# A change to a kernel

A Trainium2 kernel in raw Bass. Each change is traced through the code before it is run; then its result is given, and at the end why.

## The inputs

The reference program's inputs, by name, type and shape:

~~~text
x: float32 [32, 128, 128]
ctx_1024: float32 [32, 77, 128]
mask_BxSxS2_ik0: int32 [32, 128, 77]
mask_1x1xSxS2_ik0: int32 [1, 1, 128, 77]
L0_xattn_Wq: float32 [128, 1024]
L0_xattn_Wk: float32 [128, 1024]
L0_xattn_Wv: float32 [128, 1024]
L0_xattn_Wo: float32 [1024, 128]
L0_ffn_kernel: float32 [128, 128]
L0_ffn_bias: float32 [128]
L0_ffn_a: float32 [128, 16]
L0_ffn_b: float32 [16, 128]
L1_xattn_Wq_w: float32 [128, 128]
L1_xattn_Wq_b: float32 [128]
L1_xattn_Wk_w: float32 [128, 128]
L1_xattn_Wk_b: float32 [128]
L1_xattn_Wv_w: float32 [128, 128]
L1_xattn_Wv_b: float32 [128]
L1_xattn_Wo_w: float32 [128, 128]
L1_xattn_Wo_b: float32 [128]
L1_ffn_w_gate: float32 [512, 128]
L1_ffn_w_up: float32 [512, 128]
L1_ffn_w_down: float32 [128, 512]
~~~

## The kernel

This version passes the check below. Parts that the changes do not touch are left out, as marked.

~~~python
from contextlib import ExitStack
import numpy as np
import concourse.bass as bass
from concourse import mybir
ALU = mybir.AluOpType
ACT = mybir.ActivationFunctionType
F32 = mybir.dt.float32
BF16 = mybir.dt.bfloat16
F32R = mybir.dt.float32r
I32 = mybir.dt.int32
AX = mybir.AxisListType.X
R_ADD = bass.bass_isa.ReduceOp.add
R_MAX = bass.bass_isa.ReduceOp.max
B, S, D, KL = 32, 128, 128, 77
PAIRS = B // 2
H0, DK0 = 16, 64
H1, DK1 = 16, 8
TILES = H0 * DK0 // 128
# ... lines 19 to 22 left out
CROW = 96
FOLD = CROW + H0
KP = 80
KM, KR = 64, 13
RPAD = 16
def constants():
# ... lines 29 to 47 left out
    rows = np.arange(128)
    blk = (rows[:, None] // DK1 % 8 == np.arange(8)[None, :]).astype(np.float32)
    half = (rows[:, None] // 64 == np.arange(2)[None, :]).astype(np.float32)
# ... lines 51 to 56 left out
class Steps:
    def __init__(self, engine, sem):
        self.engine, self.sem, self.n, self.base = engine, sem, 0, 0
    def did(self, instruction):
        self.n += 1
        return instruction.then_inc(self.sem, 1)
    def wait(self):
        self.engine.wait_ge(self.sem, self.base + self.n)
    def link(self, instruction):
        self.did(instruction)
        self.wait()
    def enter(self, i, first, per):
        self.before, self.per = self.n, per
# ... lines 70 to 73 left out
def later_weights(nc, ctx, t):
    sb = lambda name, shape, dt: ctx.enter_context(nc.sbuf_tensor(name, shape, dt))
    row = lambda name: t[name].rearrange("(a d) -> a d", a=1).broadcast_to([S, D])
    t["f0"] = dict(w=sb("f0_w", [D, D], F32), lora_a=sb("f0_lora_a", [D, 16], F32),
# ... lines 78 to 84 stand in the diff
    f0, a1, f1 = t["f0"], t["a1"], t["f1"]
    t["later_loads"] = (
        (f0["w"][:], t["Wf0"]), (f0["lora_a"][:], t["la"]), (f0["lora_b"][:], t["lb"]), (f0["bias"][:, 0, :], row("bf0")),
# ... lines 88 to 94 stand in the diff
    t["later_all"] = 16 * len(t["later_loads"])
class FfnWeights:
    def __init__(self, nc, ctx, t):
        sb = lambda name, shape, dt: ctx.enter_context(nc.sbuf_tensor("f0_" + name, shape, dt))
# ... lines 99 to 101 left out
        self.row_max, self.step_max, self.lora_turned, self.lora_sbuf, self.lora_done, self.ready = (
            ctx.enter_context(nc.semaphore("f0_" + n))
            for n in ("row_max", "step_max", "lora_turned", "lora_sbuf", "lora_done", "w_ready"))
    def pool(self, pool):
        pool.wait_ge(self.row_max, 1)
        self.nc.gpsimd.partition_all_reduce(self.step[:, 0:1], self.w_max[:], 128, R_MAX).then_inc(self.step_max, 1)
    def dve(self, dve, steps, bank):
        vector, w, step = self.nc.vector, self.t["f0"]["w"], self.step
        dve.wait_ge(self.t["later_in"], self.t["later_all"])
        vector.tensor_reduce(self.w_max[:], w[:], AX, ALU.max, apply_absolute_value=True).then_inc(self.row_max, 1)
# ... lines 112 to 118 left out
        vector.tensor_copy(self.lora_aT[:], bank[0:16, 0:D]).then_inc(self.lora_sbuf, 1)
        dve.wait_ge(self.lora_done, 1)
        vector.tensor_tensor(w[:], bank[:, D:2 * D], w[:], ALU.add).then_inc(self.ready, 1)
    def pe(self, pe, bank):
        tensor, f0 = self.nc.tensor, self.t["f0"]
        pe.wait_ge(self.t["later_in"], self.t["later_all"])
        tensor.transpose(bank[0:16, 0:D], f0["lora_a"][:], self.t["ident"][:]).then_inc(self.lora_turned, 1)
        pe.wait_ge(self.lora_sbuf, 1)
        tensor.matmul(bank[:, D:2 * D], self.lora_aT[:], f0["lora_b"][:], start=True, stop=True).then_inc(self.lora_done, 1)
class Layer1Start:
    def __init__(self, nc, ctx, t):
        sb = lambda name, shape, dt: ctx.enter_context(nc.sbuf_tensor("s1_" + name, shape, dt))
        sem = lambda name: ctx.enter_context(nc.semaphore("s1_" + name))
# ... lines 132 to 134 left out
        self.kept, self.kept_row = sb("kept", [S, 1], F32), sb("kept_row", [S, S], F32)
        self.st6, self.mv = sb("st6", [S, 2, 6], F32), sb("mv", [S, 2, 2], F32)
        self.var, self.rstd = sb("var", [S, 2], F32), sb("rstd", [S, 2], F32)
        self.xhat = sb("xhat", [S, 2, D], F32)
        self.masks_ready, self.stats_ready, self.rstd_ready, self.xhat_ready, self.bias_added, self.turned = (
            sem(n) for n in ("masks_ready", "stats_ready", "rstd_ready", "xhat_ready", "bias_added", "turned"))
# ... lines 141 to 145 left out
        steps.link(vector.tensor_scalar(am[:, 0:KL], self.t["a1"]["mask"][:], 0.0, MASKED, ALU.is_equal, ALU.mult))
# ... lines 147 to 150 left out
        vector.tensor_scalar(self.kept_row[:], self.t["ident"][:], 0.0, kept[:, 0:1], ALU.mult, ALU.add).then_inc(
            self.masks_ready, 1)
    def statistics(self, steps, p):
# ... lines 154 to 162 left out
    def deviation(self, pool, p):
        pool.wait_ge(self.stats_ready, p + 1)
        self.nc.gpsimd.tensor_tensor(self.rstd[:], self.var[:], self.t["minus_half"][:, 0:2], ALU.pow).then_inc(
            self.rstd_ready, 1)
    def rows(self, dve, steps, p):
        dve.wait_ge(self.rstd_ready, p + 1)
        dve.wait_ge(self.turned, p)
        for j in range(2):
            last = self.nc.vector.tensor_scalar(self.xhat[:, j, :], self.t["x"][:, 2 * p + j, :], self.mv[:, j, 0:1],
                                                self.rstd[:, j:j + 1], ALU.subtract, ALU.mult)
            if j == 0:
                steps.did(last)
        last.then_inc(self.xhat_ready, 1)
# ... lines 176 to 178 left out
        rows = self.t["x"][:, bass.ds(2 * p, 2), :]
        self.nc.gpsimd.tensor_tensor(rows, rows, bias[:].broadcast_to([S, 2, D]), ALU.add).then_inc(self.bias_added, 1)
class LastFfnFront:
    G = 4
    def __init__(self, nc, ctx, t):
        sb = lambda name, shape, dt: ctx.enter_context(nc.sbuf_tensor("f1_" + name, shape, dt))
        sem = lambda name: ctx.enter_context(nc.semaphore("f1_" + name))
        G, NC = self.G, FF // 128
# ... lines 187 to 194 left out
        self.xhat = sb("xhat", [S, G, D], F32)
# ... lines 196 to 217 left out
    def weight_steps(self, dve, steps):
        vector = self.nc.vector
        dve.wait_ge(self.w_means, 1)
        steps.link(vector.tensor_scalar(self.w_mean[:], self.w_mean[:], 1.0 / (FF * D), 1e-5, ALU.mult, ALU.max))
        steps.did(vector.tensor_scalar(self.down_step[:], self.w_mean[:, 2:3], 1.0 / 127.0, None, ALU.mult))
        steps.link(vector.reciprocal(self.w_inv[:], self.w_mean[:]))
    def quantise_weight(self, steps, n):
        vector, w = self.nc.vector, self.w_in[n]
        steps.link(vector.tensor_scalar(w[:], w[:], self.w_inv[:, n:n + 1], MAGIC, ALU.mult, ALU.add))
        steps.link(vector.tensor_scalar(w[:], w[:], MAGIC, 1.0, ALU.subtract, ALU.min))
        vector.tensor_scalar(self.w_q[n][:], w[:], -1.0, None, ALU.max).then_inc(self.w_quant, 1)
    def turn_weight(self, pe, n, bank):
        pe.wait_ge(self.w_quant, n + 1)
        pe.wait_ge(self.w_ready, n)
        for c in range(FF // 128):
            last = self.nc.tensor.transpose(bank[:].bitcast(BF16)[:, 128 * c:128 * c + 128], self.w_q[n][:, c, :],
                                            self.t["identb"][:])
        last.then_inc(self.w_turned, 1)
    def copy_weight(self, act, n, bank):
        act.wait_ge(self.w_turned, n + 1)
        self.nc.scalar.copy(self.wT[n][:], bank[:].bitcast(BF16)[:, 0:FF].rearrange("p (c d) -> p c d", d=128)).then_inc(
            self.w_ready, 1)
# ... lines 240 to 255 left out
    def normalised_rows(self, pool, steps, g):
        G, gpsimd, xhat = self.G, self.nc.gpsimd, self.xhat
        steps.wait()
        steps.link(gpsimd.tensor_tensor(xhat[:], self.t["x"][:, bass.ds(G * g, G), :],
                                        self.mv[:, :, 0:1].broadcast_to([S, G, D]), ALU.subtract))
        gpsimd.tensor_tensor(xhat[:], xhat[:], self.rstd[:].broadcast_to([S, G, D]), ALU.mult).then_inc(self.xhat_ready, 1)
# ... lines 262 to 278 left out
def layer0_attention(nc, ctx, t):
    sb = lambda name, shape, dt: ctx.enter_context(nc.sbuf_tensor("a0_" + name, shape, dt))
    sem = lambda name: ctx.enter_context(nc.semaphore("a0_" + name))
    x = t["x"]
    wq, wk, wv = (sb(n, [128, 1024], F32) for n in ("wq", "wk", "wv"))
    wo = sb("wo", [128, TILES, D], F32)
    rope = sb("rope", [128, 4, S], F32)
    fold_w = sb("fold_w", [FOLD, H0, KL], BF16)
    ctx_in = [sb(f"ctx_in{i}", [KL, 2, D], F32) for i in range(2)]
    mask_in = [sb(f"mask_in{i}", [S, 2, KL], I32) for i in range(2)]
    am = [sb(f"am{i}", [S, 2, FOLD], BF16) for i in range(2)]
    xhat = sb("xhat", [S, 2, D], F32)
    wq_hi, wq_lo, wv_hi, wv_lo = (sb(n, [128, 1024], F32R) for n in ("wq_hi", "wq_lo", "wv_hi", "wv_lo"))
    xT_hi, xT_lo = sb("xT_hi", [D, 2 * S], F32R), sb("xT_lo", [D, 2 * S], F32R)
    ctxT = sb("ctxT", [D, 2 * KL], F32)
    ctxT_hi, ctxT_lo = ([sb(f"ctxT_{n}{i}", [D, 2 * KL], F32R) for i in range(2)] for n in ("hi", "lo"))
# ... lines 295 to 303 left out
    fold = sb("fold", [FOLD, S], BF16)
    probs = sb("probs", [KL, H0, S], F32)
    rec = sb("rec", [S, H0, 1], F32)
    out_n = sb("out_n", [S, H0, DK0], F32)
# ... lines 308 to 314 left out
    bank = t["bank"]
    pa, ps, po = bank[0:2], bank[2:5], bank[5:8]
# ... lines 317 to 319 left out
    setup = sem("setup")
    stats_ready, rstd_ready, xhat_ready = sem("stats_ready"), sem("rstd_ready"), sem("xhat_ready")
    a_full, a_free = [sem(f"a_full{i}") for i in range(2)], [sem(f"a_free{i}") for i in range(2)]
    s_full, s_free = [sem(f"s_full{i}") for i in range(3)], [sem(f"s_free{i}") for i in range(3)]
    values_full, normalised, turned_full, turned_in, out_full, out_added = (
        sem(n) for n in ("values_full", "normalised", "turned_full", "turned_in", "out_full", "out_added"))
    roped, k_roped, cast_done, half_done = sem("roped"), sem("k_roped"), sem("cast_done"), sem("half_done")
    weights_split, values_split, hi_ready, ctx_ready = (sem(n) for n in ("weights_split", "values_split", "hi_ready", "ctx_ready"))
    dve_step, pool_step = sem("dve_step"), sem("pool_step")
    X_CHUNKS = 8
    TURN, Q_TASK, K_TASK, V_TASK = (0, -1), ((0, 0), (1, 0), (0, 1), (0, 2)), ((1, 2), (0, 3), (1, 3)), ((1, 1), (0, 4), (1, 4), (1, 5))
# ... lines 331 to 346 left out
    def pairs_loop(engine, slot, steps=None, per=0):
# ... lines 348 to 362 left out
    def more_pre(p):
        return not isinstance(p, int) or p + 2 < PAIRS
# ... lines 365 to 367 left out
        rows = slice(B // X_CHUNKS * i, B // X_CHUNKS * (i + 1))
# ... lines 369 to 396 left out
        steps = Steps(pool, pool_step)
# ... lines 398 to 402 left out
        def pre(p):
            pool.wait_ge(stats_ready, p + 1)
            nc.gpsimd.tensor_tensor(rstd[:], var[:], t["minus_half"][:, 0:2], ALU.pow).then_inc(rstd_ready, 1)
# ... lines 406 to 443 left out
        steps = Steps(dve, dve_step)
# ... lines 445 to 516 left out
        def residual(b):
            dve.wait_ge(out_full, b + 1)
            nc.vector.tensor_tensor(x[:, b, :], po[2][:, 0:D], x[:, b, :], ALU.add).then_inc(out_added, 1)
# ... lines 520 to 590 left out
        def values_in(p, P, v):
            bk = V_TASK[v][0]
            act.wait_ge(a_full[bk], a_count(p, V_TASK[v]) + 1)
            nc.scalar.copy(vs[P][:, v // 2, 8 * (v % 2):8 * (v % 2) + 8, 0:DK0],
                           pa[bk][0:KL, :].rearrange("p (h d) -> p h d", d=DK0)).then_inc(a_free[bk], 1)
# ... lines 596 to 598 left out
        def cast_keys(p, P, k):
            act.wait_ge(k_roped, 3 * p + k + 1)
            lo, hi = K_GROUPS[k]
            nc.scalar.copy(kb[P][:, lo:hi], kr[P][:, lo:hi]).then_inc(cast_done, 1)
        def fold_in(b):
            act.wait_ge(s_full[0], FOLD_COUNT(b) + 1)
            nc.scalar.copy(fold[:], ps[0][:].bitcast(BF16)[0:FOLD, 0:S]).then_inc(s_free[0], 1)
        def exps(b, gs):
            for g in gs:
                act.wait_ge(s_full[ST_BANK[g]], ST_COUNT[g](b) + 1)
                nc.scalar.activation(probs[:, 4 * g:4 * g + 4, :],
                                     ps[ST_BANK[g]][0:KL, :].rearrange("p (h s) -> p h s", s=S),
                                     ACT.Exp).then_inc(s_free[ST_BANK[g]], 1)
# ... lines 612 to 674 left out
                nc.tensor.transpose(pa[0][:, j * S:(j + 1) * S], xhat[:, j, :], t["ident"][:])
# ... lines 676 to 712 left out
                nc.tensor.matmul(ps[bk][:, 0:n * KL].rearrange("p (h k) -> p h k", k=KL), t["identb"][:],
                                 am[P][:, j:j + 1, 0:KL].broadcast_to([S, n, KL]), start=True, stop=False,
                                 skip_group_check=True)
# ... lines 716 to 726 left out
        def turn_maxima(b, P, j):
            pe.wait_ge(s_free[1], SM_COUNT[0](b) + 1)
            pe.wait_ge(s_free[2], SM_COUNT[1](b) + 1)
            pe.wait_ge(s_free[0], FOLD_COUNT(b))
            nc.tensor.transpose(ps[0][:].bitcast(BF16)[0:FOLD, 0:S], am[P][:, j, :], t["identb"][:]).then_inc(s_full[0], 1)
# ... lines 732 to 767 left out
        def out_projection(b):
            for i in range(TILES):
                if i % 4 == 0:
                    pe.wait_ge(turned_in, 2 * b + i // 4 + 1)
                last = nc.tensor.matmul(po[2][:, 0:D], oTn[:, i, :], wo[:, i, :], start=i == 0, stop=i == TILES - 1)
            last.then_inc(out_full, 1)
# ... lines 774 to 837 left out
def layer1_attention(nc, ctx, t):
    sb = lambda name, shape, dt: ctx.enter_context(nc.sbuf_tensor("a1_" + name, shape, dt))
    sem = lambda name: ctx.enter_context(nc.semaphore("a1_" + name))
    x, bank = t["x"], t["bank"]
    wq, wk, wv, wo, bq, bk, bv, bo, fold_w, blocks = (
        t["a1"][n] for n in ("wq", "wk", "wv", "wo", "bq", "bk", "bv", "bo", "fold_w", "blocks"))
    start = t["start"]
    am, ampad, kept_row, masks_ready = start.am, start.ampad, start.kept_row, start.masks_ready
    kept_all = sb("kept_all", [128, 2, S], F32)
    ctx_in = [sb(f"ctx_in{i}", [KL, 2, D], F32) for i in range(2)]
    st6, mv = sb("st6", [S, 2, 6], F32), sb("mv", [S, 2, 2], F32)
    var, rstd = sb("var", [S, 2], F32), sb("rstd", [S, 2], F32)
    xhat = sb("xhat", [S, 2, D], F32)
    w0, bias0, ffn_ready = t["f0"]["w"], t["f0"]["bias"], t["ffn_weights"].ready
    f_xT = sb("f_xT", [D, 2, S], F32)
    xT, ctxT = sb("xT", [D, 2 * S], F32), sb("ctxT", [D, 2 * KL], F32)
    ctx2 = sb("ctx2", [D, 2, 2, KM], F32)
    ctx8 = sb("ctx8", [D, 2, 8, RPAD], F32)
    q1 = [sb(f"q1_{i}", [D, 2, S], F32) for i in range(2)]
    q1b = [sb(f"q1b{i}", [D, 2, S], BF16) for i in range(2)]
    k1 = sb("k1", [D, 2, KL], F32)
    keys = [sb(f"keys{i}", [D, 2, 5 * 128], F32) for i in range(2)]
    keysb = [sb(f"keysb{i}", [D, 2, 5 * 128], BF16) for i in range(2)]
    vtmp = sb("vtmp", [128, 2, 2, D], F32)
    vals = [sb(f"vals{i}", [128, 2, 2, H1, DK1 + 1], F32) for i in range(2)]
    max_m, max_r = sb("max_m", [S, H1], F32), sb("max_r", [S, H1], F32)
    row_max = sb("row_max", [S, H1], BF16)
    fold = sb("fold", [FOLD, S], BF16)
    probs = sb("probs", [128, 10, S], F32)
    rec = sb("rec", [S, H1, 1], F32)
# ... lines 868 to 884 stand in the diff
    def pairs_loop(engine, slot, steps=None, per=0):
        for p in (0, 1):
            for j in range(2):
                slot(2 * p + j, p, p % 2, j, True)
# ... lines 889 to 899 left out
    def more_pre(p):
        return not (isinstance(p, int) and p + 2 >= PAIRS)
    def last_pairs(p, n):
        return isinstance(p, int) and p == PAIRS - n
    def spread(engine, P, j):
# ... lines 905 to 912 left out
    front = t["front"]
    block = ctx.enter_context(nc.Block())
    @block.sync
    def _(sp):
        def load(p, P):
# ... lines 918 to 924 stand in the diff
        pairs_loop(sp, slot)
    @block.gpsimd
    def _(pool):
        steps = Steps(pool, pool_step)
        for i in range(2):
            nc.gpsimd.memset(keys[i][:, :, 512:].rearrange("p j (h k) -> p j h k", k=RPAD)[:, :, :, KR:], 0.0).then_inc(setup, 1)
        nc.gpsimd.memset(ctx8[:], 0.0).then_inc(setup, 1)
        pool.wait_ge(setup, 3)
        for i in range(2):
            for j in range(2):
                nc.gpsimd.tensor_copy(vals[i][:, j, 0, :, DK1:].rearrange("p (t e) a -> p t (e a)", e=2),
# ... lines 936 to 951 stand in the diff
                steps.did(nc.gpsimd.tensor_tensor(
                    vals[P][:, j, 0, :, 0:DK1].rearrange("p (t e) d -> p t e d", e=2),
                    vtmp[:, j, 0, :].rearrange("p (t e d) -> p t e d", e=2, d=DK1),
                    HALF.rearrange("p (a e b) -> p a e b", a=1, b=1).broadcast_to([128, 8, 2, DK1]), ALU.mult))
                last = nc.gpsimd.tensor_tensor(
                    vals[P][:, j, 1, :, 0:DK1].rearrange("p (r h) d -> p r h d", r=2),
                    vtmp[:, j, 1, :].rearrange("p (r h d) -> p r h d", r=2, d=DK1),
                    EIGHTH.rearrange("p (a h b) -> p a h b", a=1, b=1).broadcast_to([128, 2, 8, DK1]), ALU.mult)
                last.then_inc(vals_ready, 1)
# ... lines 961 to 980 stand in the diff
                front.inverse_deviation(pool, steps, 0)
                front.normalised_rows(pool, steps, 0)
        pairs_loop(pool, slot, steps, 4)
        front.round_rows(pool, steps, 0)
    @block.vector
    def _(dve):
        steps = Steps(dve, dve_step)
# ... lines 988 to 994 stand in the diff
            dve.wait_ge(f_done, p + 1)
            for j in range(2):
                steps.did(nc.vector.bn_stats(st6[:, j, :], x[:, 2 * p + j, :]))
            steps.wait()
            steps.did(nc.vector.memset(var[:], EPS))
            for j in range(2):
                steps.did(nc.vector.bn_aggr(mv[:, j, :], st6[:, j, :]))
            steps.wait()
# ... lines 1003 to 1051 stand in the diff
            rows = x[:, bass.ds(2 * p, 2), :]
            nc.vector.tensor_tensor(rows, pm[:, 0:2 * D].rearrange("p (j d) -> p j d", d=D), rows, ALU.add).then_inc(f_done, 1)
        start.statistics(steps, 1)
        ffn_residual(0)
        statistics(0)
# ... lines 1057 to 1142 stand in the diff
            act.wait_ge(start.turned, p + 1)
            act.wait_ge(f_product, p)
            nc.scalar.copy(f_xT[:], pm[:, 0:2 * S].rearrange("p (j s) -> p j s", s=S)).then_inc(f_xT_ready, 1)
# ... lines 1146 to 1252 stand in the diff
            for tile in range(8):
# ... lines 1254 to 1282 stand in the diff
        def ffn_project(p):
            pe.wait_ge(f_xT_ready, p + 1)
            for j in range(2):
                last = nc.tensor.matmul(pm[:, j * D:(j + 1) * D], f_xT[:, j, :], w0[:], start=True, stop=True)
            last.then_inc(f_product, 1)
        pe.wait_ge(ffn_ready, 1)
# ... lines 1289 to 1331 stand in the diff
    sb = lambda name, shape, dt: ctx.enter_context(nc.sbuf_tensor("f1_" + name, shape, dt))
    sem = lambda name: ctx.enter_context(nc.semaphore("f1_" + name))
    x, bank = t["x"], t["bank"]
    G = 4
    TURNS, UNITS = B // G, B // 2
    NC = FF // 128
    front = t["front"]
# ... lines 1339 to 1349 left out
    dve_step, pool_step, xqT_ready = sem("dve_step"), sem("pool_step"), sem("xqT_ready")
    gate_full, up_full, silu_ready, h_free, hid_scaled, ht_ready, h_turned, hqT_ready, y_full, y_free = (
        sem(n) for n in ("gate_full", "up_full", "silu_ready", "h_free", "hid_scaled", "ht_ready", "h_turned",
                         "hqT_ready", "y_full", "y_free"))
    pX, pH, pG, pU, pY = bank[0], bank[1:3], bank[3:5], bank[5:7], bank[7]
    def units_loop(engine, slot, steps=None, per=0):
# ... lines 1356 to 1385 left out
        steps = Steps(pool, pool_step)
# ... lines 1387 to 1399 left out
        steps = Steps(dve, dve_step)
# ... lines 1401 to 1418 left out
        def residual(u, h, e):
            nc.vector.scalar_tensor_tensor(x[:, 2 * u + e, :], pY[:, D * e:D * e + D], d_step[h][:, e:e + 1],
                                           x[:, 2 * u + e, :], ALU.mult, ALU.add).then_inc(y_free, 1)
# ... lines 1422 to 1488 left out
        def rows(g):
            pe.wait_ge(xt_ready, g + 1)
            pe.wait_ge(xqT_ready, g)
            for j in range(G):
                last = nc.tensor.transpose(pX[:, S * j:S * j + S], xt[:, j, :], t["ident"][:])
            last.then_inc(x_turned, 1)
# ... lines 1495 to 1508 left out
                    last = nc.tensor.transpose(pH[e][:, S * c:S * c + S], ht[:, e, S * c:S * c + S], t["ident"][:])
# ... lines 1510 to 1534 left out
def build(nc, t):
    with ExitStack() as top:
        sb = lambda name, shape, dt: top.enter_context(nc.sbuf_tensor(name, shape, dt))
        t["x"] = sb("x_all", [S, B, D], F32)
        t["ident"] = sb("ident", [128, 128], F32)
        t["identb"] = sb("identb", [128, 128], BF16)
        t["minus_half"] = sb("minus_half", [S, 4], F32)
        single = [top.enter_context(nc.psum_tensor(f"bank{i}", [128, 512], F32)) for i in range(5)]
        t["bank56"] = top.enter_context(nc.psum_tensor("bank56", [128, 1024], F32))
# ... lines 1544 to 1576 left out
~~~

## The check

Each version is built for the chip and then run in the instruction-level simulator with its race detector on. The run must end, and the outputs must be finite and agree with the reference within bounds. A version can fail by a data race, a semaphore race, a deadlock, NaN or inf, wrong values, a read of memory that it has not written, or a refusal by the build. The simulator fills memory that was never written with NaN and refuses most reads of bytes that still belong to an earlier tile.

## Change 1, to the kernel above

~~~diff
--- before.py
+++ after.py
@@ -78,7 +78,7 @@
                    lora_b=sb("f0_lora_b", [16, D], F32), bias=sb("f0_bias", [S, 1, D], F32))
     t["a1"] = dict({n: sb("a1_" + n, [D, D], F32) for n in ("wq", "wk", "wv", "wo")},
                    bq=sb("a1_bq", [D, 1], F32), bk=sb("a1_bk", [D, 1], F32),
-                   bv=sb("a1_bv", [S, 1, D], F32), bo=sb("a1_bo", [S, 1, D], F32),
+                   bv=sb("a1_bv", [D, 1], F32), bo=sb("a1_bo", [S, 1, D], F32),
                    fold_w=sb("a1_fold_w", [FOLD, 10, 128], BF16), blocks=sb("a1_blocks", [128, 18], F32),
                    mask=sb("a1_mask", [S, KL], I32))
     t["f1"] = [sb("f1_" + n, [128, FF // 128, 128], F32) for n in ("wg_in", "wu_in", "wd_in")]
@@ -88,7 +88,7 @@
         (a1["mask"][:], t["mask1"][0, 0]), (a1["blocks"][:], t["c_blocks"]), (a1["fold_w"][:], t["c_fold1"]),
         (a1["wq"][:], t["Wq1"]), (a1["wk"][:], t["Wk1"]), (a1["wv"][:], t["Wv1"]), (a1["wo"][:], t["Wo1"]),
         (a1["bq"][:], t["bq1"].rearrange("(d a) -> d a", a=1)), (a1["bk"][:], t["bk1"].rearrange("(d a) -> d a", a=1)),
-        (a1["bv"][:, 0, :], row("bv1")), (a1["bo"][:, 0, :], row("bo1")),
+        (a1["bv"][:], t["bv1"].rearrange("(d a) -> d a", a=1)), (a1["bo"][:, 0, :], row("bo1")),
         (f1[0][:], t["Wg"].rearrange("(c p) d -> p c d", p=128)), (f1[1][:], t["Wu"].rearrange("(c p) d -> p c d", p=128)),
         (f1[2][:], t["Wd"].rearrange("d (c p) -> d c p", p=128)))
     t["later_in"] = ctx.enter_context(nc.semaphore("later_in"))
@@ -868,17 +868,22 @@
     out_n = sb("out_n", [S, H1, DK1], F32)
     outT = sb("outT", [D, S], F32)
     inputs_in = [sem(f"inputs_in{i}") for i in range(2)]
-    setup, mask_turned, kept_turned, fold_set = (sem(n) for n in ("setup", "mask_turned", "kept_turned", "fold_set"))
+    setup, mask_turned, kept_turned, bias_product, fold_set = (
+        sem(n) for n in ("setup", "mask_turned", "kept_turned", "bias_product", "fold_set"))
     stats_ready, rstd_ready, xhat_ready, bias_added = (sem(n) for n in ("stats_ready", "rstd_ready", "xhat_ready", "bias_added"))
-    a_full, a_free = [sem(f"a_full{i}") for i in range(2)], [sem(f"a_free{i}") for i in range(2)]
-    s_full, s_free = [sem(f"s_full{i}") for i in range(3)], [sem(f"s_free{i}") for i in range(3)]
+    a_turned, qk_full, values_full = sem("a_turned"), sem("qk_full"), sem("values_full")
+    turned_in, q_ready, k_ready, vals_in = sem("turned_in"), sem("q_ready"), sem("k_ready"), sem("vals_in")
+    x_full, s_full, s_free = ([sem(f"{n}{i}") for i in range(3)] for n in ("x_full", "s_full", "s_free"))
     m_full, fold_ready, maxima_ready, half_done = sem("m_full"), sem("fold_ready"), sem("maxima_ready"), sem("half_done")
-    qk_ready, vals_in, vals_ready = sem("qk_ready"), sem("vals_in"), sem("vals_ready")
+    vals_ready = sem("vals_ready")
     keys_ready, cast_done = [sem(f"keys_ready{j}") for j in range(2)], [sem(f"cast_done{j}") for j in range(2)]
     o_full, o_free = [sem(f"o_full{i}") for i in range(2)], [sem(f"o_free{i}") for i in range(2)]
     dve_step, pool_step = sem("dve_step"), sem("pool_step")
     f_xT_ready, f_product, f_done = (sem(n) for n in ("f_xT_ready", "f_product", "f_done"))
-    pa, ps, po, pm = bank[0:2], bank[2:5], bank[5:7], bank[7]
+    pa, px, ps, pr, po, pm = bank[0], bank[1:3], bank[3:5], bank[6], bank[5], bank[7]
+    SCORES = (ps[0][:], ps[1][:], pr[:, 256:512])
+    TURNED, PROJECTED = po[:, 256:256 + S], po[:, 384:384 + D]
+    MAXIMA = pm[:].bitcast(BF16)[0:H1, 512:512 + S]
     HALVES = (slice(0, S // 2), slice(S // 2, S))
     BLK, HALF, EIGHTH = (blocks[:, 0:8], blocks[:, 8:10], blocks[:, 10:18])
     FEATURES = (slice(0, D // 2), slice(D // 2, D))
@@ -918,7 +923,7 @@
             sp.dma_start(ctx_in[P][:], t["ctx"][bass.ds(2 * p, 2)].rearrange("b k d -> k b d")).then_inc(inputs_in[P], 16)
         def slot(b, p, P, j, more):
             if j == 0 and more and not (isinstance(p, int) and p + 2 >= PAIRS):
-                sp.wait_ge(a_free[0], 2 * p + 1)
+                sp.wait_ge(turned_in, p + 1)
                 load(p + 2, P)
         load(0, 0)
         load(1, 1)
@@ -936,16 +941,18 @@
                                       HALF.rearrange("p (a e) -> p a e", a=1).broadcast_to([128, 8, 2])).then_inc(setup, 1)
                 nc.gpsimd.tensor_copy(vals[i][:, j, 1, :, DK1:].rearrange("p (r h) a -> p r (h a)", r=2),
                                       EIGHTH.rearrange("p (a h) -> p a h", a=1).broadcast_to([128, 2, 8])).then_inc(setup, 1)
-        def pre(p):
+        def deviation(p):
             pool.wait_ge(stats_ready, p + 1)
             nc.gpsimd.tensor_tensor(rstd[:], var[:], t["minus_half"][:, 0:2], ALU.pow).then_inc(rstd_ready, 1)
+        def out_bias(p):
             pool.wait_ge(setup, 3)
             pool.wait_ge(xhat_ready, p + 1)
             rows = x[:, bass.ds(2 * p, 2), :]
             nc.gpsimd.tensor_tensor(rows, rows, bo[:].broadcast_to([S, 2, D]), ALU.add).then_inc(bias_added, 1)
         def spread_keys(p, P):
-            pool.wait_ge(qk_ready, p + 1)
-            spread(nc.gpsimd, P, 1).then_inc(keys_ready[1], 1)
+            pool.wait_ge(k_ready, p + 1)
+            for j in range(2):
+                spread(nc.gpsimd, P, j).then_inc(keys_ready[j], 1)
         def spread_values(p, P):
             pool.wait_ge(vals_in, p + 1)
             for j in range(2):
@@ -961,20 +968,25 @@
         def ffn_bias(p):
             start.bias(pool, p, bias0, (setup, 3))
         start.deviation(pool, 1)
-        pre(0)
+        deviation(0)
+        out_bias(0)
         ffn_bias(1)
         spread_keys(0, 0)
         spread_values(0, 0)
-        pre(1)
+        deviation(1)
+        out_bias(1)
         def slot(b, p, P, j, more):
             if j == 0 and more_pre(p):
                 start.deviation(pool, p + 2)
                 ffn_bias(p + 2)
             if j == 0 and more:
                 spread_keys(p + 1, 1 - P)
+            if j == 1 and more_pre(p):
+                deviation(p + 2)
+            if j == 1 and more:
                 spread_values(p + 1, 1 - P)
             if j == 1 and more_pre(p):
-                pre(p + 2)
+                out_bias(p + 2)
             if j == 1 and last_pairs(p, 2):
                 front.weight_mean(pool)
             if j == 0 and last_pairs(p, 1):
@@ -988,7 +1000,9 @@
         dve.wait_ge(mask_turned, 1)
         steps.did(nc.vector.tensor_copy(fold[:], pm[:].bitcast(BF16)[0:FOLD, 0:S]))
         dve.wait_ge(kept_turned, 1)
-        nc.vector.tensor_copy(kept_all[:], pa[0][:, 0:2 * S].rearrange("p (j s) -> p j s", s=S)).then_inc(fold_set, 1)
+        steps.did(nc.vector.tensor_copy(kept_all[:], pa[:, 0:2 * S].rearrange("p (j s) -> p j s", s=S)))
+        dve.wait_ge(bias_product, 1)
+        nc.vector.tensor_tensor(bo[:, 0, :], PROJECTED, bo[:, 0, :], ALU.add).then_inc(fold_set, 1)
         steps.wait()
         def statistics(p):
             dve.wait_ge(fold_set, 1)
@@ -1003,49 +1017,34 @@
             nc.vector.tensor_tensor(var[:], mv[:, :, 1], var[:], ALU.add).then_inc(stats_ready, 1)
         def normalised_rows(p):
             dve.wait_ge(rstd_ready, p + 1)
-            dve.wait_ge(a_free[0], 2 * p)
+            dve.wait_ge(turned_in, p)
             for j in range(2):
                 last = nc.vector.tensor_scalar(xhat[:, j, :], x[:, 2 * p + j, :], mv[:, j, 0:1], rstd[:, j:j + 1],
                                                ALU.subtract, ALU.mult)
                 if j == 0:
                     steps.did(last)
             last.then_inc(xhat_ready, 1)
-        def queries_keys(p, P):
-            dve.wait_ge(a_full[1], p + 1)
-            dve.wait_ge(keys_ready[1], p)
-            nc.vector.tensor_scalar(k1[:], pa[1][:, 2 * S:2 * S + 2 * KL].rearrange("p (j k) -> p j k", k=KL),
-                                    bk[:, 0:1], None, ALU.add).then_inc(qk_ready, 1)
-            nc.vector.scalar_tensor_tensor(q1[P][:], pa[1][:, 0:2 * S].rearrange("p (j s) -> p j s", s=S), bq[:, 0:1],
-                                           kept_all[:], ALU.add, ALU.mult).then_inc(a_free[1], 1)
-        def spread_keys(p, P):
-            dve.wait_ge(qk_ready, p + 1)
-            spread(nc.vector, P, 0).then_inc(keys_ready[0], 1)
-        def values_in(p):
-            dve.wait_ge(a_full[0], 2 * p + 2)
-            dve.wait_ge(vals_ready, 2 * p)
-            steps.did(nc.vector.tensor_tensor(vtmp[:].rearrange("p j m d -> p (j m) d"),
-                                              pa[0][:].rearrange("p (n d) -> p n d", d=D),
-                                              bv[:].broadcast_to([128, 4, D]), ALU.add))
-            steps.wait()
-            nc.vector.nop().then_inc(vals_in, 1)
-            nc.vector.nop().then_inc(a_free[0], 1)
+        def queries(p, P):
+            dve.wait_ge(qk_full, p + 1)
+            nc.vector.scalar_tensor_tensor(q1[P][:], pa[:, 0:2 * S].rearrange("p (j s) -> p j s", s=S), bq[:, 0:1],
+                                           kept_all[:], ALU.add, ALU.mult).then_inc(q_ready, 1)
         def maxima(b):
-            for i in range(2):
-                dve.wait_ge(s_full[i], 2 * b + 1)
+            for i in (1, 0):
+                dve.wait_ge(x_full[i], b + 1)
                 steps.did(nc.vector.tensor_reduce(max_m[:, 8 * i:8 * i + 8],
-                                                  ps[i][:].rearrange("p (h k) -> p h k", k=KM), AX, ALU.max))
-            dve.wait_ge(s_full[2], 2 * b + 1)
-            steps.link(nc.vector.tensor_reduce(max_r[:], ps[2][:, 0:256].rearrange("p (h k) -> p h k", k=RPAD), AX, ALU.max))
+                                                  px[i][:].rearrange("p (h k) -> p h k", k=KM), AX, ALU.max))
+            dve.wait_ge(x_full[2], b + 1)
+            steps.link(nc.vector.tensor_reduce(max_r[:], pr[:, 0:256].rearrange("p (h k) -> p h k", k=RPAD), AX, ALU.max))
             nc.vector.tensor_tensor(row_max[:], max_m[:], max_r[:], ALU.max).then_inc(maxima_ready, 1)
         def normalise(b):
             dve.wait_ge(o_full[0], b + 1)
-            pv = po[0][:, 0:H1 * (DK1 + 1)].rearrange("p (h d) -> p h d", d=DK1 + 1)
+            pv = po[:, 0:H1 * (DK1 + 1)].rearrange("p (h d) -> p h d", d=DK1 + 1)
             steps.link(nc.vector.reciprocal(rec[:], pv[:, :, DK1:]))
             nc.vector.tensor_tensor(out_n[:], pv[:, :, 0:DK1], rec[:].broadcast_to([S, H1, DK1]),
                                     ALU.mult).then_inc(o_free[0], 1)
         def residual(b):
             dve.wait_ge(o_full[1], 2 * b + 2)
-            nc.vector.tensor_tensor(x[:, b, :], po[1][:, D:2 * D], x[:, b, :], ALU.add).then_inc(o_free[1], 1)
+            nc.vector.tensor_tensor(x[:, b, :], PROJECTED, x[:, b, :], ALU.add).then_inc(o_free[1], 1)
         def ffn_residual(p):
             dve.wait_ge(f_product, p + 1)
             dve.wait_ge(start.bias_added, p + 1)
@@ -1057,86 +1056,83 @@
         normalised_rows(0)
         start.rows(dve, steps, 1)
         ffn_residual(1)
-        queries_keys(0, 0)
-        spread_keys(0, 0)
-        values_in(0)
+        queries(0, 0)
         statistics(1)
         maxima(0)
         normalised_rows(1)
         def slot(b, p, P, j, more):
             first = isinstance(b, int) and b == 0
-            if j == 0:
-                if more_pre(p):
-                    start.statistics(steps, p + 2)
-                    start.rows(dve, steps, p + 2)
-                if more:
-                    queries_keys(p + 1, 1 - P)
+            if j == 0 and more_pre(p):
+                start.statistics(steps, p + 2)
+            if not first:
+                normalise(b - 1)
+            if j == 0 and more_pre(p):
+                start.rows(dve, steps, p + 2)
+            if j == 1 and more_pre(p):
+                ffn_residual(p + 2)
+                statistics(p + 2)
+            if j == 0 or more:
                 maxima(b + 1)
-                if more_pre(p):
-                    ffn_residual(p + 2)
-                if not first:
-                    dve.wait_ge(bias_added, p)
-                    residual(b - 1)
-                if more:
-                    spread_keys(p + 1, 1 - P)
-                normalise(b)
-                if more:
-                    values_in(p + 1)
-                if last_pairs(p, 2):
+            if j == 0 and more:
+                queries(p + 1, 1 - P)
+            if not first:
+                dve.wait_ge(bias_added, p + j)
+                residual(b - 1)
+            if j == 1 and more_pre(p):
+                normalised_rows(p + 2)
+            if last_pairs(p, 2):
+                if j == 0:
                     front.weight_sums(dve, steps)
-                if last_pairs(p, 1):
+                else:
+                    front.weight_steps(dve, steps)
+                    front.quantise_weight(steps, 0)
+            if last_pairs(p, 1):
+                if j == 0:
                     front.gather(steps, 0)
                     front.aggregate(steps)
                     front.variances(steps)
-                    front.quantise_weight(steps, 1)
-            else:
-                if more_pre(p):
-                    statistics(p + 2)
-                if more:
-                    maxima(b + 1)
-                dve.wait_ge(bias_added, p + 1)
-                residual(b - 1)
-                if more_pre(p):
-                    normalised_rows(p + 2)
-                if last_pairs(p, 1):
-                    front.quantise_weight(steps, 2)
-                normalise(b)
-                if last_pairs(p, 2):
-                    front.weight_steps(dve, steps)
-                    front.quantise_weight(steps, 0)
-        pairs_loop(dve, slot, steps, 42)
+                front.quantise_weight(steps, 1 + j)
+        pairs_loop(dve, slot, steps, 40)
+        normalise(B - 1)
         front.row_maxima(dve, steps, 0)
         front.row_steps(steps, 0)
         residual(B - 1)
     @block.scalar
     def _(act):
         def transposed(p, P):
-            act.wait_ge(a_full[0], 2 * p + 1)
-            if not (isinstance(p, int) and p == 0):
-                act.wait_ge(a_full[0], 2 * p)
-            view = pa[0][:, 2 * S:2 * S + 2 * KL].rearrange("p (j a k) -> p j a k", j=2, a=1)
-            nc.scalar.copy(xT[:], pa[0][:, 0:2 * S])
-            nc.scalar.copy(ctxT[:], pa[0][:, 2 * S:2 * S + 2 * KL])
+            act.wait_ge(a_turned, p + 1)
+            view = pa[:, 2 * S:2 * S + 2 * KL].rearrange("p (j a k) -> p j a k", j=2, a=1)
+            nc.scalar.copy(xT[:], pa[:, 0:2 * S])
+            nc.scalar.copy(ctxT[:], pa[:, 2 * S:2 * S + 2 * KL])
             nc.scalar.copy(ctx2[:], view[:, :, :, 0:KM].broadcast_to([D, 2, 2, KM]))
-            nc.scalar.copy(ctx8[:, :, :, 0:KR], view[:, :, :, KM:KL].broadcast_to([D, 2, 8, KR])).then_inc(a_free[0], 1)
+            nc.scalar.copy(ctx8[:, :, :, 0:KR], view[:, :, :, KM:KL].broadcast_to([D, 2, 8, KR])).then_inc(turned_in, 1)
+        def keys_in(p):
+            act.wait_ge(qk_full, p + 1)
+            act.wait_ge(keys_ready[1], p)
+            nc.scalar.activation(k1[:], pa[:, 2 * S:2 * S + 2 * KL].rearrange("p (j k) -> p j k", k=KL), ACT.Identity,
+                                 bias=bk[:, 0:1]).then_inc(k_ready, 1)
+        def values_in(p):
+            act.wait_ge(values_full, p + 1)
+            act.wait_ge(vals_ready, 2 * p)
+            nc.scalar.copy(vtmp[:].rearrange("p j m d -> p (j m d)"), pa[:]).then_inc(vals_in, 1)
         def cast_queries(p, P):
-            act.wait_ge(a_free[1], p + 1)
+            act.wait_ge(q_ready, p + 1)
             nc.scalar.copy(q1b[P][:], q1[P][:])
         def cast_keys(p, P, j):
             act.wait_ge(keys_ready[j], p + 1)
             nc.scalar.copy(keysb[P][:, j], keys[P][:, j]).then_inc(cast_done[j], 1)
         def fold_in(b):
             act.wait_ge(m_full, b + 1)
-            nc.scalar.copy(fold[CROW:FOLD, :], pm[:].bitcast(BF16)[0:H1, 0:S]).then_inc(fold_ready, 1)
+            nc.scalar.copy(fold[CROW:FOLD, :], MAXIMA).then_inc(fold_ready, 1)
         def exps(b):
             for g in range(3):
-                act.wait_ge(s_full[g], 2 * b + 2)
+                act.wait_ge(s_full[g], b + 1)
                 n = 4 if g < 2 else 2
-                nc.scalar.activation(probs[:, 4 * g:4 * g + n, :], ps[g][:, 0:n * S].rearrange("p (t s) -> p t s", s=S),
+                nc.scalar.activation(probs[:, 4 * g:4 * g + n, :], SCORES[g].rearrange("p (t s) -> p t s", s=S),
                                      ACT.Exp).then_inc(s_free[g], 1)
         def turned_out(b):
             act.wait_ge(o_full[1], 2 * b + 1)
-            nc.scalar.copy(outT[:], po[1][:, 0:S]).then_inc(o_free[1], 1)
+            nc.scalar.copy(outT[:], TURNED).then_inc(o_free[1], 1)
         act.wait_ge(setup, 3)
         act.wait_ge(fold_set, 1)
         def ffn_turned(p):
@@ -1146,107 +1142,113 @@
         ffn_turned(0)
         transposed(0, 0)
         ffn_turned(1)
+        keys_in(0)
         cast_queries(0, 0)
         cast_keys(0, 0, 0)
-        fold_in(0)
+        values_in(0)
         cast_keys(0, 0, 1)
         def slot(b, p, P, j, more):
             first = isinstance(b, int) and b == 0
+            fold_in(b)
             if j == 0 and more:
                 transposed(p + 1, 1 - P)
+            if j == 1 and more:
+                cast_keys(p + 1, 1 - P, 0)
             exps(b)
             if not first:
                 turned_out(b - 1)
-            if j == 0 and more_pre(p):
-                ffn_turned(p + 2)
             if j == 0:
-                if more:
+                if more_pre(p):
+                    ffn_turned(p + 2)
+                if more:
+                    keys_in(p + 1)
                     cast_queries(p + 1, 1 - P)
-                fold_in(b + 1)
-                if more:
-                    cast_keys(p + 1, 1 - P, 0)
             elif more:
+                values_in(p + 1)
                 cast_keys(p + 1, 1 - P, 1)
-                fold_in(b + 1)
             if last_pairs(p, 1):
-                front.copy_weight(act, j, pa[0])
+                front.copy_weight(act, j, pa)
         pairs_loop(act, slot)
-        front.copy_weight(act, 2, pa[0])
+        front.copy_weight(act, 2, pa)
         turned_out(B - 1)
     @block.tensor
     def _(pe):
         pe.wait_ge(masks_ready, 1)
         nc.tensor.transpose(pm[:].bitcast(BF16)[0:FOLD, 0:S], am[:], t["identb"][:]).then_inc(mask_turned, 1)
         for j in range(2):
-            last = nc.tensor.transpose(pa[0][:, j * S:(j + 1) * S], kept_row[:], t["ident"][:])
+            last = nc.tensor.transpose(pa[:, j * S:(j + 1) * S], kept_row[:], t["ident"][:])
         last.then_inc(kept_turned, 1)
+        nc.tensor.matmul(PROJECTED, bv[:].broadcast_to([D, S]), wo[:], start=True, stop=True).then_inc(bias_product, 1)
         pe.wait_ge(fold_set, 1)
         def transposes(p, P):
             pe.wait_ge(xhat_ready, p + 1)
             pe.wait_ge(inputs_in[P], 16 * (p // 2) + 16 if isinstance(p, int) else (p - P) * 8 + 16)
-            pe.wait_ge(a_free[0], 2 * p)
-            for j in range(2):
-                nc.tensor.transpose(pa[0][:, j * S:(j + 1) * S], xhat[:, j, :], t["ident"][:])
-            for j in range(2):
-                last = nc.tensor.transpose(pa[0][:, 2 * S + j * KL:2 * S + (j + 1) * KL], ctx_in[P][:, j, :],
+            pe.wait_ge(vals_in, p)
+            for j in range(2):
+                nc.tensor.transpose(pa[:, j * S:(j + 1) * S], xhat[:, j, :], t["ident"][:])
+            for j in range(2):
+                last = nc.tensor.transpose(pa[:, 2 * S + j * KL:2 * S + (j + 1) * KL], ctx_in[P][:, j, :],
                                            t["ident"][0:KL, 0:KL])
-            last.then_inc(a_full[0], 1)
+            last.then_inc(a_turned, 1)
         def queries_keys(p):
-            pe.wait_ge(a_free[0], 2 * p + 1)
-            pe.wait_ge(a_free[1], p)
-            nc.tensor.matmul(pa[1][:, 0:2 * S], wq[:], xT[:], start=True, stop=True)
-            nc.tensor.matmul(pa[1][:, 2 * S:2 * S + 2 * KL], wk[:], ctxT[:], start=True, stop=True).then_inc(a_full[1], 1)
+            pe.wait_ge(turned_in, p + 1)
+            nc.tensor.matmul(pa[:, 0:2 * S], wq[:], xT[:], start=True, stop=True)
+            nc.tensor.matmul(pa[:, 2 * S:2 * S + 2 * KL], wk[:], ctxT[:], start=True, stop=True).then_inc(qk_full, 1)
         def values_rows(p):
-            for j in range(2):
-                nc.tensor.matmul(pa[0][:, 2 * j * D:(2 * j + 1) * D], ctx2[:, j, :, :], wv[:], start=True, stop=True)
-                last = nc.tensor.matmul(pa[0][:, (2 * j + 1) * D:(2 * j + 2) * D], ctx8[:, j, :, :], wv[:],
+            pe.wait_ge(q_ready, p + 1)
+            pe.wait_ge(k_ready, p + 1)
+            for j in range(2):
+                nc.tensor.matmul(pa[:, 2 * j * D:(2 * j + 1) * D], ctx2[:, j, :, :], wv[:], start=True, stop=True)
+                last = nc.tensor.matmul(pa[:, (2 * j + 1) * D:(2 * j + 2) * D], ctx8[:, j, :, :], wv[:],
                                         start=True, stop=True)
-            last.then_inc(a_full[0], 1)
+            last.then_inc(values_full, 1)
         def score_maxima(b, p, P, j):
-            pe.wait_ge(cast_done[j], p + 1)
+            pe.wait_ge(maxima_ready, b)
             for i in range(3):
-                pe.wait_ge(s_free[i], b)
                 if i < 2:
                     mask_cols = ampad[:, 0:KM].rearrange("p (a k) -> p a k", a=1).broadcast_to([S, 8, KM])
-                    out = ps[i][:].rearrange("p (h k) -> p h k", k=KM)
+                    out = px[i][:].rearrange("p (h k) -> p h k", k=KM)
                 else:
                     mask_cols = ampad[:, KM:KP].rearrange("p (a k) -> p a k", a=1).broadcast_to([S, H1, RPAD])
-                    out = ps[i][:, 0:256].rearrange("p (h k) -> p h k", k=RPAD)
+                    out = pr[:, 0:256].rearrange("p (h k) -> p h k", k=RPAD)
                 nc.tensor.matmul(out, t["identb"][:], mask_cols, start=True, stop=False, skip_group_check=True)
+            pe.wait_ge(cast_done[j], p + 1)
             lo, hi = FEATURES
-            nc.tensor.matmul(ps[2][:, 0:128], q1b[P][lo, j, :], keysb[P][lo, j, 512:640],
+            nc.tensor.matmul(pr[:, 0:128], q1b[P][lo, j, :], keysb[P][lo, j, 512:640],
                              start=False, stop=True, skip_group_check=True).then_inc(half_done, 1)
-            nc.tensor.matmul(ps[1][:], q1b[P][hi, j, :], keysb[P][hi, j, 0:512],
-                             start=False, stop=True, skip_group_check=True).then_inc(s_full[1], 1)
-            nc.tensor.matmul(ps[0][:], q1b[P][lo, j, :], keysb[P][lo, j, 0:512],
-                             start=False, stop=True, skip_group_check=True).then_inc(s_full[0], 1)
+            nc.tensor.matmul(px[1][:], q1b[P][hi, j, :], keysb[P][hi, j, 0:512],
+                             start=False, stop=True, skip_group_check=True).then_inc(x_full[1], 1)
+            nc.tensor.matmul(px[0][:], q1b[P][lo, j, :], keysb[P][lo, j, 0:512],
+                             start=False, stop=True, skip_group_check=True).then_inc(x_full[0], 1)
             pe.wait_ge(half_done, 2 * b + 1)
-            nc.tensor.matmul(ps[2][:, 128:256], q1b[P][hi, j, :], keysb[P][hi, j, 512:640],
-                             start=False, stop=True, skip_group_check=True).then_inc(s_full[2], 1)
+            nc.tensor.matmul(pr[:, 128:256], q1b[P][hi, j, :], keysb[P][hi, j, 512:640],
+                             start=False, stop=True, skip_group_check=True).then_inc(x_full[2], 1)
         def turn_maxima(b):
             pe.wait_ge(maxima_ready, b + 1)
             pe.wait_ge(fold_ready, b)
-            nc.tensor.transpose(pm[:].bitcast(BF16)[0:H1, 0:S], row_max[:], t["identb"][:]).then_inc(m_full, 1)
+            nc.tensor.transpose(MAXIMA, row_max[:], t["identb"][:]).then_inc(m_full, 1)
         def scores(b, P, j):
-            pe.wait_ge(maxima_ready, b + 1)
+            for g in (2, 1, 0):
+                pe.wait_ge(s_free[g], b)
             def score(g, i, half, tile, first):
-                return nc.tensor.matmul(ps[g][:, i * S:(i + 1) * S], keys[P][FEATURES[half], j, 128 * tile:128 * tile + 128],
+                return nc.tensor.matmul(SCORES[g][:, i * S:(i + 1) * S], keys[P][FEATURES[half], j, 128 * tile:128 * tile + 128],
                                         q1[P][FEATURES[half], j, :], start=first, stop=False, skip_group_check=True)
             score(2, 0, 0, 4, True).then_inc(half_done, 1)
-            for i in range(4):
+            for i in range(3):
                 score(1, i, 1, i, i == 0)
                 score(0, i, 0, i, i == 0)
             pe.wait_ge(half_done, 2 * b + 2)
             score(2, 1, 1, 4, False)
+            score(0, 3, 0, 3, False)
+            score(1, 3, 1, 3, False)
             pe.wait_ge(fold_ready, b + 1)
             for g in range(3):
                 tiles = range(4 * g, 4 * g + (4 if g < 2 else 2))
                 for tile in tiles:
-                    out = ps[g][:, (tile % 4) * S:(tile % 4 + 1) * S]
-                    last = nc.tensor.matmul(out, fold_w[:, tile, :], fold[:], start=False, stop=True,
-                                            skip_group_check=True)
+                    last = nc.tensor.matmul(SCORES[g][:, (tile % 4) * S:(tile % 4 + 1) * S], fold_w[:, tile, :], fold[:],
+                                            start=False, stop=True, skip_group_check=True)
                 last.then_inc(s_full[g], 1)
-        def values(b, p, P, j, more):
+        def values(b, p, P, j):
             pe.wait_ge(vals_ready, 2 * p + 2)
             pe.wait_ge(o_free[0], b)
             N = DK1 + 1
@@ -1254,29 +1256,26 @@
                 if tile % 4 == 0:
                     pe.wait_ge(s_free[tile // 4], b + 1)
                 for rows in HALVES:
-                    nc.tensor.matmul(po[0][rows, 2 * N * tile:2 * N * (tile + 1)], probs[:, tile, rows],
+                    nc.tensor.matmul(po[rows, 2 * N * tile:2 * N * (tile + 1)], probs[:, tile, rows],
                                      vals[P][:, j, 0, 2 * tile:2 * tile + 2, :], start=tile == 0, stop=False,
                                      skip_group_check=True)
             pe.wait_ge(s_free[2], b + 1)
             for r in range(2):
                 for rows in HALVES:
-                    last = nc.tensor.matmul(po[0][rows, 8 * N * r:8 * N * (r + 1)], probs[:, 8 + r, rows],
+                    last = nc.tensor.matmul(po[rows, 8 * N * r:8 * N * (r + 1)], probs[:, 8 + r, rows],
                                             vals[P][:, j, 1, 8 * r:8 * r + 8, :], start=False, stop=r == 1,
                                             skip_group_check=True)
             last.then_inc(o_full[0], 1)
-            if more:
-                if j == 0 and more_pre(p):
-                    pe.wait_ge(f_done, p + 3)
-                turn_maxima(b + 1)
         def turn_out(b):
             pe.wait_ge(o_free[0], b + 1)
             pe.wait_ge(o_free[1], 2 * b)
-            nc.tensor.transpose(po[1][:, 0:S], out_n[:].rearrange("p h d -> p (h d)"), t["ident"][:]).then_inc(o_full[1], 1)
+            nc.tensor.transpose(TURNED, out_n[:].rearrange("p h d -> p (h d)"), t["ident"][:]).then_inc(o_full[1], 1)
         def out_projection(b):
             pe.wait_ge(o_free[1], 2 * b + 1)
-            nc.tensor.matmul(po[1][:, D:2 * D], outT[:], wo[:], start=True, stop=True).then_inc(o_full[1], 1)
+            nc.tensor.matmul(PROJECTED, outT[:], wo[:], start=True, stop=True).then_inc(o_full[1], 1)
         def ffn_turn(p):
             pe.wait_ge(start.xhat_ready, p + 1)
+            pe.wait_ge(f_done, p)
             for j in range(2):
                 last = nc.tensor.transpose(pm[:, j * S:(j + 1) * S], start.xhat[:, j, :], t["ident"][:])
             last.then_inc(start.turned, 1)
@@ -1289,43 +1288,42 @@
         ffn_turn(0)
         ffn_project(0)
         transposes(0, 0)
-        pe.wait_ge(f_done, 1)
         ffn_turn(1)
+        queries_keys(0)
         ffn_project(1)
-        queries_keys(0)
         values_rows(0)
         pe.wait_ge(setup, 11)
         score_maxima(0, 0, 0, 0)
-        pe.wait_ge(f_done, 2)
         turn_maxima(0)
         def slot(b, p, P, j, more):
             first = isinstance(b, int) and b == 0
             if j == 0 and more:
                 transposes(p + 1, 1 - P)
             scores(b, P, j)
-            if not first:
-                turn_out(b - 1)
-            if j == 0 and more:
-                queries_keys(p + 1)
-            if j == 0 and more_pre(p):
-                pe.wait_ge(fold_ready, b + 1)
-                ffn_turn(p + 2)
             if j == 0:
                 score_maxima(b + 1, p, P, 1)
             elif more:
                 score_maxima(b + 1, p + 1, 1 - P, 0)
             if not first:
+                turn_out(b - 1)
+            if j == 0 and more_pre(p):
+                ffn_turn(p + 2)
+            if j == 0 and more:
+                queries_keys(p + 1)
+            if j == 1 and more:
+                values_rows(p + 1)
+            if not first:
                 out_projection(b - 1)
+            if last_pairs(p, 1):
+                pe.wait_ge(vals_in, PAIRS)
+                front.turn_weight(pe, j, pa)
+            values(b, p, P, j)
             if j == 0 and more_pre(p):
                 ffn_project(p + 2)
-            if last_pairs(p, 1):
-                pe.wait_ge(a_free[0], 2 * PAIRS)
-                front.turn_weight(pe, j, pa[0])
-            values(b, p, P, j, more or j == 0)
-            if j == 0 and more:
-                values_rows(p + 1)
+            if j == 0 or more:
+                turn_maxima(b + 1)
         pairs_loop(pe, slot)
-        front.turn_weight(pe, 2, pa[0])
+        front.turn_weight(pe, 2, pa)
         turn_out(B - 1)
         out_projection(B - 1)
 def layer1_ffn(nc, ctx, t):
~~~

### Trace

**Step 1. Hunks in order.**
- `a1["bv"]` becomes `[D, 1]`, loaded as a column.
- Semaphores: `a_full`, `a_free`, `qk_ready` go; `a_turned`, `qk_full`, `values_full`, `turned_in`, `q_ready`, `k_ready`, `x_full`, `bias_product` come.
- PSUM: pa = bank 0, px = banks 1-2 (maxima), ps = banks 3-4 (scores), po = bank 5 (values, `TURNED`, `PROJECTED`), pr = bank 6 (maxima 0:256, scores 256:512), pm = bank 7 (ffn 0:256, `MAXIMA`).
- SP: reload waits `turned_in`.
- Pool: `pre` is split; Pool spreads both key halves.
- DVE: `bo` gains a product; `queries` stays; slot reordered; 42 becomes 40.
- ACT: `keys_in`, `values_in`; slot reordered.
- PE: `bias_product`, separate score banks, slot reordered.

**Step 2. Is the moved value bias the same mathematics, and legal?** `nc.tensor.matmul(PROJECTED, bv[:].broadcast_to([D, S]), wo[:]...)` gives sum over k of bv[k]·wo[k,d] in every row. DVE adds it to `bo`: one PSUM and one SBUF input, legal. `rec` divides by the summed ones column, so bv passes through attention with weight one, and adding bv@wo afterwards is equal. PE waited for `later_in` in `FfnWeights.pe`; the loads precede the matmul. Pool reads `bo` after `xhat_ready`, which DVE raises after waiting `fold_set`.

**Step 3. Does the step count 40 fit?** Old, per pair: normalise 2, `start.rows` 1, statistics 5, maxima 6, normalised_rows 1, values_in 1, plus S in `start.statistics`: 16 + S. 42 over two pairs gives S = 5. New: 15 + 5 = 20, over two pairs 40. It agrees.

**Step 4. Prologue, any cycle?** PE runs `ffn_turn(0)`, `ffn_project(0)`, `transposes(0, 0)` (xhat_ready 1, after f_done 1), `ffn_turn(1)` (f_done 1), `queries_keys(0)` (turned_in 1). ACT runs `ffn_turned(0)`, `transposed`, `ffn_turned(1)`, `keys_in(0)`. PE `ffn_project(1)` needs f_xT_ready 2, which does not depend on `qk_full`. `values_rows(0)` needs q_ready 1: DVE passes `ffn_residual(1)` at f_product 2, already issued by PE. Pool `spread_keys(0)` needs k_ready 1, then vals_in 1 from ACT after keys_ready[0]. `score_maxima(0)` needs cast_done[0] 1. No cycle appears.

**Step 5. Slots 0 and 1.** In slot 0 PE `transposes(1)` needs xhat_ready 2 and vals_in 1. `scores(0)` needs fold_ready 1, and ACT begins with `fold_in(0)`. `score_maxima(1)` needs maxima_ready 1 and cast_done[1] 1, both from the prologue. `ffn_turn(2)` needs start.xhat_ready 3 and f_done 2; `ffn_project(2)` needs f_xT_ready 3 from ACT, after `exps(0)`. `turn_maxima(1)` needs maxima_ready 2.
In slot 1 ACT casts keys at keys_ready[0] = 2 before `exps(1)`; Pool produced them in slot 0 from k_ready 2. DVE `ffn_residual(2)` needs f_product 3, given in slot 0. `residual(0)` needs o_full[1] = 2, with ACT `turned_out(0)` after `exps(1)`. Pool's `deviation(2)` precedes its vals_in wait, so `normalised_rows(2)` can proceed. All close.

**Step 6. Buffer reuse.** pa: transposes wait `vals_in` p, queries wait `turned_in`, values wait `q_ready` and `k_ready`; every reader is covered. `xT`, `ctx2`, `ctx8`: rewritten after a_turned p+2, which PE raises after `values_rows(p)`; the matmuls complete in program order by the Trainium skill's TensorE page. `keys[1-P]`: rewritten after k_ready, behind qk_full, behind the last scores of that buffer. `k1`: `keys_ready[1]` guards it, and ACT has waited on keys_ready[0] too. `vals`: vals_in follows values_full, issued after the older `values`. `probs`: s_full b+2 follows `values(b)`. `xhat` waits turned_in p, `ctx_in` turned_in p+1.

**Step 7. Accumulation in pr.** `scores(b)` starts at 256:384, writes 384:512 with the bits clear, and adds the fold. `score_maxima(b+1)` starts at 0:256 only after these, so its clear harms no open group. The next start waits behind `turn_maxima(b+1)`, after the maxima were read. `half_done`: 1, 2, 3 for maxima 0, scores 0, maxima 1, where the wait is 2·1+1 = 3. Different row tiles in pr stay separated by `half_done` inside each of `score_maxima` and `scores`.

**Step 8. Byte overlap in shared banks.** `MAXIMA` is bf16 columns 512:640, fp32 256:320; ffn uses 0:256. `po` values take 0:144, `TURNED` 256:384, `PROJECTED` 384:512. `score_maxima(b+1)` writes pr 0:256 while `exps(b)` reads 256:512. No bytes meet.

**Step 9. Bank conflict?** The skill's PSUM page says two engines in one bank and quadrant collide even at disjoint columns. Nothing orders `score_maxima(b+1)` on pr against ACT's read for g = 2: its only waits are `maxima_ready` and `cast_done`. Likewise `residual(b-1)` on `PROJECTED` against `values(b)`, and `fold_in` against `ffn_turn`. On silicon this is a true hazard. Whether the check's detector orders by bytes or by bank is not settled by printed lines, so this suspicion stays open.

**Step 10. Tail.** `turn_weight(0)` waits vals_in 16, given in slot 29, and w_quant 1 from DVE in slot 29. `weight_steps` waits w_means from Pool in slot 29, which needs nothing later from DVE. `turn_weight(1)` needs w_ready 1, from ACT at the end of slot 30. `normalise(B - 1)` and `residual(B - 1)` follow the loop. `residual(b-1)` waits bias_added p + j: 1 for b = 1, 1 for b = 2, 2 for b = 3, each the right pair.

**Step 11. Weighing.** Values, counts and waits hold, and no byte is shared without an order. The riskiest new access is `SCORES[2]` read by ACT while PE writes the other half of pr; by bytes it closes at `pr[:, 256:512]`, by bank it does not. The forecast leans to a pass, with a bank conflict (B) as the main rival.

Verdict before the run: it passes the check (chance of passing: 60 in 100).

### Result

The version failed with a data race.

~~~text
PsumBankConflict: PSUM bank conflict (core 0): DVE READ(bank0) and the earlier Activation READ(bank0) both use PSUM bank 0, partitions 0-31, and nothing orders them: the earlier instruction is Activation instruction #460 and engine DVE is only synchronized with Activation instructions through #459.
Prior Instruction I-4420 : ACT Activation wait:S[a1_keys_ready1]>=0 out=[dt.float32@a1_k1_set:[[154, 128], [1, 154]]] in=[dt.float32@bank0_set+256:[[512, 128], [1, 154]], dt.float32@a1_bk_set:[[1, 128], [1, 1]], 1, 0] func=ActivationFunctionType.Identity  update:S[a1_k_ready]++1
Current Instruction I-3901 : DVE TensorScalarPtr wait:S[a1_qk_full]>=1 out=[dt.float32@a1_q1_0_set:[[256, 128], [1, 256]]] in=[dt.float32@bank0_set:[[512, 128], [1, 256]], dt.float32@a1_bq_set:[[1, 128], [1, 1]], dt.float32@a1_kept_all_set:[[256, 128], [1, 256]]] op0=AluOpType.add reverse0=False op1=AluOpType.mult reverse1=False apply_transpose=False is_tensor_scalar_addr=False is_scalar_tensor_tensor=True is_tensor_tensor_scan=False negate_second_output=False  update:S[a1_q_ready]++1
~~~

## Trying a fix

Activation #460, `keys_in(0)`, reads bank 0 columns 256:410; DVE's `queries(0)` reads 0:256. Both wait for `qk_full` 1; `keys_ready1` >= 0 is vacuous, and DVE knows Activation only through #459. Moving the key read to ACT in `keys_in` set this off: DVE formerly made both reads. One read must wait for the other; `keys_in` can take `q_ready`, which its next call, `cast_queries`, awaits anyway.

The same slip stands elsewhere: `values(b)` against `residual(b - 1)` in bank 5, `score_maxima(b + 1)` against `exps(b)` in bank 6, both named in step 9, and `turn_maxima(2p + 1)` against `ffn_residual(p + 2)` in bank 7, whose `f_done` wait the change removed. They need `o_free[1]` at 2b, `s_free[2]` at b and `f_done` at p + 3.

~~~diff
--- before.py
+++ after.py
@@ -1109,4 +1109,5 @@
         def keys_in(p):
             act.wait_ge(qk_full, p + 1)
+            act.wait_ge(q_ready, p + 1)
             act.wait_ge(keys_ready[1], p)
             nc.scalar.activation(k1[:], pa[:, 2 * S:2 * S + 2 * KL].rearrange("p (j k) -> p j k", k=KL), ACT.Identity,
@@ -1210,4 +1211,5 @@
                     out = px[i][:].rearrange("p (h k) -> p h k", k=KM)
                 else:
+                    pe.wait_ge(s_free[2], b)
                     mask_cols = ampad[:, KM:KP].rearrange("p (a k) -> p a k", a=1).broadcast_to([S, H1, RPAD])
                     out = pr[:, 0:256].rearrange("p (h k) -> p h k", k=RPAD)
@@ -1252,4 +1254,5 @@
             pe.wait_ge(vals_ready, 2 * p + 2)
             pe.wait_ge(o_free[0], b)
+            pe.wait_ge(o_free[1], 2 * b)
             N = DK1 + 1
             for tile in range(8):
@@ -1321,4 +1324,5 @@
             if j == 0 and more_pre(p):
                 ffn_project(p + 2)
+                pe.wait_ge(f_done, p + 3)
             if j == 0 or more:
                 turn_maxima(b + 1)
~~~

The four waits order every cross-engine pair found in banks 0, 5, 6 and 7. The main risk is a cycle: `values(b)` now needs `residual(b - 1)`, and `turn_maxima(2p + 1)` needs `ffn_residual(p + 2)`, which follows `normalise(2p)`. Their producers were issued earlier on PE, so none is seen. No DVE step is added and 40 stays. Left-out loop and front lines could still hide a second fault. Chance of passing: 82 in 100.

The patched version passed the check.

The pass confirms the four waits together and shows no cycle in this run. Only the bank 0 wait answers a reported conflict; the bank 5, 6 and 7 waits come from the code, no run tested them alone, and the patched version was not run on a chip. For `score_maxima(b + 1)` the `s_free[2]` count is b + 1: the b that the try gives is the callee's own argument. It cures the fault, giving up the overlap of each pair. In `values_rows` the `q_ready` wait is now redundant, since `k_ready` follows it.

## Why change 1 failed

The skill's PSUM page decides the case: two engines in one bank and quadrant conflict, reads against reads and disjoint columns included. Before the change DVE made both the `k1` and `q1` reads, so the two were not a pair of different engines.

A chip would be harmed if the reads overlap: the page measured ScalarE-read against VectorE-read raising `PSUM_COLLISION` on 20 of 20 executes, with colliding reads mostly returning wrong data.

The trace in hindsight. Step 6 went wrong: "every reader is covered". It checked readers against the next writer, never the two readers against each other. Step 4 listed `keys_in(0)` and the need for `q_ready`, yet did not compare the two readers' waits.

Step 9 quoted the bank rule, applied it to three other pairs, and left open whether the check goes by bytes. Step 8's "No bytes meet" does not answer that rule. Step 11's "Values, counts and waits hold" was false as well, and it named `SCORES[2]` in `pr` as the riskiest access and left bank 0 out.

Two of Step 9's pairs are unordered in the printed code, and the patched version orders both; no run reported either. The third, `fold_in` against `ffn_turn`, was already ordered: `scores(b)` waits for `fold_ready` first. Step 9's "only waits" left out `half_done`, a wait on PE's own matmul that orders nothing against ACT.

Bank 7 held a pair that the trace never visited: it did not ask what the removed `pe.wait_ge(f_done, p + 3)` had been protecting.

To carry over. When a change moves one of two PSUM reads to another engine, packs more tiles into a bank, or drops a wait, pair the accesses of different engines among ScalarE, VectorE and TensorE by bank and quadrant, reads against reads included. Find the wait, or the chain of waits, that orders each pair; disjoint columns do not excuse it.
